# A change to a kernel

A Trainium2 kernel in raw Bass. Each change is traced through the code before it is run; then its result is given, and at the end why.

## The inputs

From the reference program:

~~~python
kernel_name = 'mk_hybrid_d1_jaxref_r4_2da719'
~~~

The reference program's inputs, by name, type and shape:

~~~text
L0_attn_a_x: float32 [2, 2048, 256]
L0_attn_a_qkv_w: float32 [768, 256]
L0_attn_a_proj_w: float32 [256, 256]
L0_attn_a_proj_b: float32 [256]
L0_attn_a_slopes: float32 [16]
L0_attn_b_proj_w: float32 [256, 256]
L0_attn_b_proj_b: float32 [256]
L0_attn_b_wq: float32 [16, 16, 16]
L0_attn_b_wk: float32 [16, 16, 16]
L0_ffn_w_router: float32 [256]
L0_ffn_W1: float32 [256, 1024]
L0_ffn_b1: float32 [1024]
L0_ffn_W2: float32 [1024, 256]
L0_ffn_b2: float32 [256]
~~~

## The kernel

This version passes the check below. Parts that the changes do not touch are left out, as marked.

~~~python
import math
from contextlib import ExitStack, contextmanager
import numpy as np
import concourse.bass as bass
from concourse import mybir
F32 = mybir.dt.float32
BF16 = mybir.dt.bfloat16
I32 = mybir.dt.int32
U32 = mybir.dt.uint32
ALU = mybir.AluOpType
ACT = mybir.ActivationFunctionType
AX = mybir.AxisListType
P = 128
BATCH, SEQ, DM = 2, 2048, 256
TOK = BATCH * SEQ
NT = TOK // P
HEADS, HD = 16, 16
DH = DM // P
# ... lines 19 to 21 left out
CHUNK = 512
NCHUNK = TOK // CHUNK
EPS = 1e-5
Q_PARTS = (0, 0, 0, 1, 1, 2)
# ... lines 26 to 29 left out
UNIT_Q = 2048
QC = UNIT_Q // CHUNK
VW = 32
GROUP = 3
P_SLOTS = 4
# ... lines 35 to 40 left out
def transpose_steps(pe, act, src, dst, ident, psum, tiles, src_ready, copied, done):
    steps = [(quad, half) for quad in range(tiles // 4) for half in range(DH)]
    def on_pe():
        for n, (quad, half) in enumerate(steps):
# ... lines 45 to 48 left out
            for j in range(4):
                last = pe.matmul(psum[:, n % 4, P * j:P * (j + 1)],
                                 src[:, 4 * quad + j, P * half:P * (half + 1)], ident[:, :],
                                 is_transpose=True, start=True, stop=True)
            last.then_inc(done, 1)
    def on_act():
        for n, (quad, half) in enumerate(steps):
# ... lines 56 to 60 left out
def semaphores(nc, phase):
    taken = []
    def sem(name):
        taken.append(nc.alloc_semaphore(f"{phase}_{name}"))
        return taken[-1]
    yield sem
    nc.clear_and_free_semaphores(taken)
# ... lines 68 to 106 stand in the diff
        def _(pe):
            on_pe, _, _ = transpose_steps(pe, None, hs, hT, sh.ident, psum, NT, hs_ready, copied, transposed)
# ... lines 109 to 118 stand in the diff
    for part in range(3):
        dst = scratch[8 * rt:8 * rt + 8, HD * part:HD * (part + 1), SEQ * b:SEQ * (b + 1)]
        eng.dma_start(dst, buf[:, part, :]).then_inc(stored, 16)
def load_queries(eng, dst, part_of, loaded):
    for part in range(3):
        at, times = HD * Q_PARTS.index(part), Q_PARTS.count(part)
        rows = part_of(part)
        eng.dma_start(dst[at:at + HD * times, :], rows.unsqueeze(0).to_broadcast([times] + list(rows.shape))).then_inc(loaded, 16)
def load_keys(eng, dst, rows_of, loaded):
    at = 0
    for n in (3, 2, 1):
        eng.dma_start(dst[at:at + HD * n, :], rows_of(n)).then_inc(loaded, 16)
        at += HD * n
HALVES_SWAPPED = [HD * (i // HD) + (i + HD // 2) % HD for i in range(32)]
def project(nc, sh, name, hT, q_dram, k_dram, rotary):
# ... lines 134 to 138 left out
    with ExitStack() as ctx:
        sb = lambda n, s, d: ctx.enter_context(nc.sbuf_tensor(f"{name}_{n}", s, d))
        sem = ctx.enter_context(semaphores(nc, name))
# ... lines 142 to 173 left out
        block = ctx.enter_context(nc.Block())
# ... lines 175 to 209 left out
        def _(pe):
            pe.wait_ge(loaded, 32)
            if not rotary:
                for n in range(2 * NCHUNK):
# ... lines 214 to 216 left out
                    for a in range(DH):
                        last = pe.matmul(proj[:, n % 4, :], wv[:, a, P * rt:P * (rt + 1)],
# ... lines 219 to 336 left out
FAR_AT = [0, 0, 4, 12]
FAR = 24
SHIFT, NEAR_SHIFT, FAR_SHIFT = 16.0, 44.0, 40.0
LEAST, MOST, MOST_BEFORE = 1e-8, 1e30, 1e20
def attention(nc, sh, name, q_dram, k_dram, keys, scale, distance=False):
    NK = keys // P
    TILES = [(kt, qc) for kt in range(NK) for qc in range(QC)]
    SIZES = groups_of(len(TILES))
    G = len(SIZES)
# ... lines 346 to 358 left out
    with ExitStack() as ctx:
        sb = lambda n, s, d: ctx.enter_context(nc.sbuf_tensor(f"{name}_{n}", s, d))
        sem = ctx.enter_context(semaphores(nc, name))
        Q = sb("Q", [rows_q, 2, UNIT_Q], BF16)
        K = sb("K", [rows_q, 2, keys], BF16)
# ... lines 364 to 370 left out
        S = ctx.enter_context(nc.psum_tensor(f"{name}_S", [P, 2, GROUP, CHUNK], F32))
        O = ctx.enter_context(nc.psum_tensor(f"{name}_O", [P, 2, CHUNK], F32))
        loaded = [sem("loaded0"), sem("loaded1")]
        scored, exped, weighed, used = sem("scored"), sem("exped"), sem("weighed"), sem("used")
        v_ready, out_copied, turned, inverted, normed = (
# ... lines 376 to 381 stand in the diff
        FILLS = 4 if distance else 2
        def load(sp, h, u):
            cols = slice(UNIT_Q * u, UNIT_Q * (u + 1))
            k_cols = cols if keys == SEQ else slice(0, keys)
            load_queries(sp, Q[:, u, :], lambda part: q_dram[h, HD * part:HD * (part + 1), cols], loaded[u])
            load_keys(sp, K[:, u, :], lambda n: k_dram[h, 0:HD * n, k_cols], loaded[u])
            if distance:
# ... lines 389 to 391 left out
            def _(sp):
                for u in range(2):
                    load(sp, 0, u)
            if distance:
                @block.scalar
                def _(act):
                    for h in range(HEADS):
                        act.activation(near[:, h, :], sh.near_d[:], ACT.Exp, bias=sh.shift[:, 1:2],
                                       scale=sh.slope8[:, h:h + 1])
                        act.activation(far[:, h, :], sh.far_d[:], ACT.Exp, bias=sh.shift[:, 2:3],
                                       scale=sh.slope8[:, h:h + 1])
            @block.gpsimd
            def _(pool):
                pool.memset(V[:], 0.0).then_inc(filled, 1)
                pool.wait_ge(filled, 1)
                pool.memset(V[:, :, :, HD:HD + 1], 1.0).then_inc(filled, 1)
                if distance:
                    pool.memset(VF[:], 0.0).then_inc(filled, 1)
                    pool.wait_ge(filled, 3)
                    pool.memset(VF[:, :, :, HD + 1:HD + 2], 1.0).then_inc(filled, 1)
                pool.wait_ge(filled, FILLS)
                if not distance:
                    for u in range(2):
                        pool.tensor_copy(V[:, u, :, 0:HD], sh.V[:, 0:NK, 0:HD]).then_inc(v_ready, 1)
            @block.vector
            def _(dve):
                if distance:
                    dve.memset(K[ROWS:rows_q, :, :], 1.0)
                dve.memset(sh.within[:], 1.0).then_inc(guarded, 1)
                dve.memset(inv[:], 0.0).then_inc(used, P_SLOTS)
                dve.memset(sums[:], 0.0).then_inc(normed, CREDIT)
        block = ctx.enter_context(nc.Block())
        out_v = sh.attn[:, :, :].rearrange("p (u j a) (h d) -> p u a j h d", u=2, j=4, d=HD)
        @block.sync
        def _(sp):
            with sp.Fori(0, HEADS - 1) as i:
                h = sp.snap(i + 1)
                frees = [sp.snap(i * G2 + G * (u + 1)) for u in range(2)]
                for u in range(2):
                    sp.wait_ge(scored, frees[u])
                    load(sp, h, u)
        def scores(pe, i, gg, first):
# ... lines 434 to 438 left out
            for n, (kt, qc) in enumerate(tiles_of(g)):
                r = rows_q if before(kt, qc) else ROWS
                last = pe.matmul(S[:, gg % 2, n, :], K[0:r, u, P * kt:P * (kt + 1)],
                                 Q[0:r, u, CHUNK * qc:CHUNK * (qc + 1)], start=True, stop=True)
            last.then_inc(scored, 1)
        def weigh(pe, i, gg):
# ... lines 445 to 448 left out
            pe.wait_ge(exped, i * G2 + gg + 1)
# ... lines 450 to 453 left out
            for n, (kt, qc) in enumerate(tiles_of(g)):
                v = VF[:, u, FAR_AT[qc] + kt, :] if before(kt, qc) else V[:, u, kt, :]
                last = pe.matmul(O[32 * qc:32 * (qc + 1), u, :], v, probs[:, gg % P_SLOTS, n, :],
                                 start=kt == 0, stop=kt == NK - 1, skip_group_check=True)
            last.then_inc(used, 1)
        def turn(pe, i, u):
            pe.wait_ge(out_copied, i * 2 + u + 1)
            for a in range(4):
                last = pe.matmul(O[:, u, P * a:P * (a + 1)], sums[:, u, P * a:P * (a + 1)], sh.ident[:, :],
                                 is_transpose=True, start=True, stop=True, skip_group_check=True)
# ... lines 464 to 470 stand in the diff
                        scores(pe, i, ahead, False)
# ... lines 472 to 485 stand in the diff
                for gg in range(G2):
                    n = SIZES[gg % G]
                    act.wait_ge(scored, i * G2 + gg + 1)
                    act.wait_ge(used, i * G2 + gg + 1)
                    act.activation(probs[:, gg % P_SLOTS, 0:n, :], S[:, gg % 2, 0:n, :], ACT.Exp,
                                   bias=sh.shift[:, 0:1], scale=scale).then_inc(exped, 1)
        @block.vector
        def _(dve):
            def copy_out(i, u):
                dve.wait_ge(used, i * G2 + G * (u + 1) + P_SLOTS)
                dve.tensor_copy(sums[:, u, :], O[:, u, :]).then_inc(out_copied, 1)
            def normalise(i, u):
                dve.wait_ge(turned, i * 2 + u + 1)
                turned_sums = O[:, u, :].rearrange("p (a j w) -> p a j w", a=4, j=4)
                dve.reciprocal(inv[:, u, :, :].rearrange("p a j -> p a j"), turned_sums[:, :, :, HD]).then_inc(inverted, 1)
                dve.wait_ge(inverted, i * 2 + u + 1)
                def within(column, limit, op):
                    dve.scalar_tensor_tensor(out=sh.within[:, :, :], in0=turned_sums[:, :, :, column], scalar=limit,
                                             in1=sh.within[:, :, :], op0=op, op1=ALU.mult).then_inc(guarded, 1)
# ... lines 505 to 509 left out
                if distance:
# ... lines 511 to 513 left out
                for a in range(4):
                    last = dve.tensor_tensor(out_v[:, u, a, :, i, :], turned_sums[:, a, :, 0:HD], inv_b[:, a],
                                             ALU.mult)
                last.then_inc(normed, 1)
# ... lines 518 to 524 stand in the diff
                        if diagonal(kt, qc):
                            dve.wait_ge(exped, i * G2 + gg + 1)
                            a = kt % QC
                            p = probs[:, gg % P_SLOTS, n, P * a:]
# ... lines 529 to 547 stand in the diff
                def values(i, u):
                    src = sh.V[:, NK * u:NK * (u + 1), :].rearrange("p t (h d) -> p t h d", d=HD)
                    pool.tensor_copy(V[:, u, :, 0:HD], src[:, :, i, :])
                    for qc in range(1, QC):
                        at, n = FAR_AT[qc], QC * qc
                        f = far[:, i, at:at + n].unsqueeze(2)
                        pool.tensor_tensor(VF[:, u, at:at + n, 0:HD], src[:, 0:n, i, :],
                                           f.to_broadcast([P, n, HD]), ALU.mult)
                    pool.tensor_copy(VF[:, u, :, HD:HD + 1], far[:, i, :].unsqueeze(2)).then_inc(v_ready, 1)
                for u in range(2):
                    values(0, u)
                with pool.Fori(1, HEADS) as i:
                    for u in range(2):
                        pool.wait_ge(used, (i - 1) * G2 + G * (u + 1) + P_SLOTS)
                        values(i, u)
def guard(nc, sh, name, distance):
    with ExitStack() as ctx:
        sb = lambda n, s, d: ctx.enter_context(nc.sbuf_tensor(f"{name}_{n}", s, d))
# ... lines 566 to 568 left out
        sem = ctx.enter_context(semaphores(nc, name))
        reduced, step = sem("reduced"), sem("step")
        block = ctx.enter_context(nc.Block())
        @block.vector
        def _(dve):
            dve.tensor_reduce(least[:, 0:1], sh.within[:, :, :], AX.XY, ALU.min).then_inc(step, 1)
            dve.wait_ge(step, 1)
            if distance:
                dve.tensor_reduce(least[:, 1:2], sh.slope8[:, :], AX.X, ALU.min).then_inc(step, 1)
                dve.wait_ge(step, 2)
                dve.scalar_tensor_tensor(out=outside[:], in0=least[:, 1:2], scalar=0.0, in1=least[:, 0:1],
                                         op0=ALU.is_ge, op1=ALU.mult).then_inc(step, 1)
                dve.wait_ge(step, 3)
                dve.tensor_scalar(outside[:], outside[:], -1.0, 1.0, ALU.mult, ALU.add).then_inc(step, 1)
            else:
                dve.tensor_scalar(outside[:], least[:, 0:1], -1.0, 1.0, ALU.mult, ALU.add).then_inc(step, 1)
            dve.wait_ge(reduced, 1)
            dve.tensor_copy(sh.flag[:], anywhere[0:1, :]).then_inc(step, 1)
            dve.wait_ge(step, 5 if distance else 3)
        @block.gpsimd
        def _(pool):
            pool.wait_ge(step, 4 if distance else 2)
            pool.partition_all_reduce(anywhere[:, :], outside[:, :], P, bass.bass_isa.ReduceOp.max).then_inc(reduced, 1)
def general_attention(nc, sh, name, q_dram, k_dram, keys, scale, distance):
# ... lines 593 to 595 left out
    with ExitStack() as ctx:
        sb = lambda n, s, d: ctx.enter_context(nc.sbuf_tensor(f"{name}_{n}", s, d))
        Q = sb("Q", [ROWS, P], BF16)
        K = sb("K", [ROWS, keys], BF16)
        L = sb("L", [P, keys], F32)
# ... lines 601 to 605 left out
        S = ctx.enter_context(nc.psum_tensor(f"{name}_S", [P, 4, CHUNK], F32))
        T = ctx.enter_context(nc.psum_tensor(f"{name}_T", [P, 2, CHUNK], F32))
        O = ctx.enter_context(nc.psum_tensor(f"{name}_O", [P, CHUNK], F32))
        sem = ctx.enter_context(semaphores(nc, name))
        loaded, scored, biased, taken, maxed, exped = (
            sem("loaded"), sem("scored"), sem("biased"), sem("taken"), sem("maxed"), sem("exped"))
        turned, copied, weighed, inverted, finished, table = (
            sem("turned"), sem("copied"), sem("weighed"), sem("inverted"), sem("finished"), sem("table"))
        with nc.Block() as block:
            @block.vector
            def _(dve):
                dve.memset(inv[:], 0.0).then_inc(finished, 1)
        block = ctx.enter_context(nc.Block())
        out_v = sh.attn[:, :, :].rearrange("p (u t) (h d) -> p u t h d", u=2, d=HD)
        v_v = sh.V[:, :, :].rearrange("p (u t) (h d) -> p u t h d", u=2, d=HD)
        def rounds(eng, body, before=None):
# ... lines 622 to 632 left out
        def _(sp):
            q_v = q_dram.rearrange("h r (u t n) -> h r u t n", u=2, n=P)
            k_v = k_dram.rearrange("h r (u n) -> h r u n", u=2)
            def load(h, u, qt, n):
                free = sp.snap(n + 1)
                sp.wait_ge(finished, free)
                load_queries(sp, Q, lambda part: q_v[h, HD * part:HD * (part + 1), u, qt, :], loaded)
                load_keys(sp, K, lambda m: k_v[h, 0:HD * m, u, :] if keys == SEQ else k_dram[h, 0:HD * m, :], loaded)
            rounds(sp, load)
        @block.tensor
        def _(pe):
            def round_(h, u, qt, n):
                pe.wait_ge(loaded, n * 96 + 96)
                for half in range(NHALF):
                    if half:
                        pe.wait_ge(taken, n * NHALF + half)
                    for j in range(4):
                        at = UNIT_Q * half + CHUNK * j
                        last = pe.matmul(S[:, j, :], Q[:, :], K[:, at:at + CHUNK], start=True, stop=True)
                    last.then_inc(scored, 1)
                pe.wait_ge(exped, n + 1)
                def weigh(quad):
                    pe.wait_ge(copied, n * NQUAD + quad + 1)
                    for j in range(4):
                        kt = 4 * quad + j
                        v = v_v[:, u, kt, h, :] if keys == SEQ else v_v[:, kt // QT, kt % QT, h, :]
                        last = pe.matmul(O[:, 0:HD], probsT[:, quad % 2, P * j:P * (j + 1)], v,
                                         start=kt == 0, stop=kt == keys // P - 1)
                    last.then_inc(weighed, 1)
                for quad in range(NQUAD):
                    for j in range(4):
                        at = CHUNK * quad + P * j
                        last = pe.matmul(T[:, quad % 2, P * j:P * (j + 1)], L[:, at:at + P], sh.ident[:, :],
                                         is_transpose=True, start=True, stop=True)
# ... lines 667 to 672 left out
        def _(act):
            def round_(h, u, qt, n):
                act.wait_ge(maxed, n + 1)
                act.activation(L[:, :], L[:, :], ACT.Exp, bias=neg_max[:, :], accum_out=total[:, :]).then_inc(exped, 1)
                for quad in range(NQUAD):
                    act.wait_ge(turned, n * NQUAD + quad + 1)
                    if quad >= 2:
                        act.wait_ge(weighed, n * NQUAD + quad - 1)
                    act.activation(probsT[:, quad % 2, :], T[:, quad % 2, :], ACT.Copy).then_inc(copied, 1)
            rounds(act, round_)
        @block.vector
        def _(dve):
# ... lines 685 to 710 left out
            rounds(dve, round_, (lambda: dve.wait_ge(table, 2)) if distance else None)
        if distance:
            @block.gpsimd
            def _(pool):
                flag = pool.value_load(sh.flag[0:1, 0:1], min_val=0, max_val=1)
                with pool.If(flag > 0):
                    pool.iota(ahead[:, :], pattern=[[1, 2 * SEQ]], base=-SEQ, channel_multiplier=-1,
                              allow_small_or_imprecise_dtypes=True).then_inc(table, 1)
                    pool.wait_ge(table, 1)
                    pool.tensor_scalar(ahead[:, :], ahead[:, :], 0.0, None, ALU.min).then_inc(table, 1)
                with pool.Else():
                    pass
def project_out(nc, sh):
    with ExitStack() as ctx:
        sb = lambda n, s, d: ctx.enter_context(nc.sbuf_tensor("po_" + n, s, d))
        sem = ctx.enter_context(semaphores(nc, "po_"))
        w = sb("w", [P, DH, DM], F32)
        bias = sb("bias", [P, DM], F32)
        T = sb("T", [P, DH, TOK], F32)
        psum = ctx.enter_context(nc.psum_tensor("po_ps", [P, 4, CHUNK], F32))
# ... lines 731 to 736 stand in the diff
        def _(sp):
            sp.dma_start(w[:], sh.dram["wo"].rearrange("(a p) n -> p a n", p=P)).then_inc(loaded, 16)
            sp.dma_start(bias[:], sh.dram["bo"].rearrange("(o n) -> o n", o=1).to_broadcast([P, DM])).then_inc(loaded, 16)
        @block.tensor
        def _(pe):
            on_pe, _, steps = transpose_steps(pe, None, sh.attn, T, sh.ident, psum, NT, lambda e, q: None,
                                              copied, transposed)
            on_pe()
            pe.wait_ge(loaded, 32)
            for t in range(NT):
                if t % 4 == 0:
                    pe.wait_ge(copied, 2 * (t // 4 + 1))
                if t >= 4:
                    pe.wait_ge(added, t - 3)
                for a in range(DH):
                    last = pe.matmul(acc[:, t % 4, 0:DM], T[:, a, P * t:P * (t + 1)], w[:, a, :],
                                     start=a == 0, stop=a == DH - 1)
                last.then_inc(done, 1)
        @block.scalar
        def _(act):
            _, on_act, _ = transpose_steps(None, act, sh.attn, T, sh.ident, psum, NT, None, copied, transposed)
            on_act()
        @block.gpsimd
        def _(pool):
            pool.wait_ge(loaded, 32)
            for t in range(NT):
                pool.tensor_tensor(sh.x[:, t, :], sh.x[:, t, :], bias[:], ALU.add).then_inc(biased, 1)
        @block.vector
        def _(dve):
            for t in range(NT):
# ... lines 767 to 784 stand in the diff
    HALF = BT // 2
    NF = FF // P
    BC = KEEP // CHUNK
    CT = CHUNK // P
    TURNS = DH * KT // 4
    with ExitStack() as ctx:
        sb = lambda n, s, d: ctx.enter_context(nc.sbuf_tensor(f"{name}_{n}", s, d))
        pb = lambda n, s: ctx.enter_context(nc.psum_tensor(f"{name}_{n}", s, F32))
        sem = ctx.enter_context(semaphores(nc, name))
        w_router = sb("w_router", [P, DM], F32)
        w1 = sb("w1", [P, DH, FF], F32)
# ... lines 796 to 803 stand in the diff
        hs = sb("hs", [P, NT, DM], F32)
        prod = sb("prod", [P, 2, DM], F32)
        scores = sb("scores", [P, NT], F32)
        gate = sb("gate", [P, NT], F32)
        scoresT = sb("scoresT", [BT, BATCH, P], F32)
        all_scores = sb("all_scores", [P, BATCH, SEQ], F32)
        compared = sb("compared", [P, 2, SEQ], BF16)
        tied = sb("tied", [P, 2, P], F32)
        counts = sb("counts", [P, NT, 3], F32)
        rank = sb("rank", [P, NT], F32)
        out_of = sb("out_of", [P, NT], F32)
        index = sb("index", [P, NT], U32)
        kept = sb("kept", [P, BATCH, KT, DM], F32)
        keptT = sb("keptT", [P, DH, KEEP], F32)
        hidden = sb("hidden", [P, 2, NF, CHUNK], F32)
        gathered = sb("gathered", [P, NT, DM], F32)
# ... lines 820 to 828 stand in the diff
        scattered = [sem(f"scattered{b}") for b in range(BATCH)]
        kept_loaded = [sem(f"kept_loaded{b}") for b in range(BATCH)]
        filled, drained, downed, biased = sem("filled"), sem("drained"), sem("downed"), sem("biased")
        stored = [sem(f"stored{b}") for b in range(BATCH)]
        gather_cleared = sem("gather_cleared")
        gathered_sem = [sem(f"gathered{n}") for n in range(2 * BATCH)]
# ... lines 835 to 840 stand in the diff
            sp.dma_start(w1[:], sh.dram["w1"].rearrange("(a p) n -> p a n", p=P)).then_inc(w1_loaded, 16)
            sp.dma_start(b1[:], sh.dram["b1"]).then_inc(w1_loaded, 16)
            sp.dma_start(w2[:], sh.dram["w2"].rearrange("(f p) n -> p f n", p=P)).then_inc(w2_loaded, 16)
            sp.dma_start(b2[:], sh.dram["b2"].rearrange("(o n) -> o n", o=1).to_broadcast([P, DM])).then_inc(w2_loaded, 16)
            def spread_scores(b):
                flat = sh.dram["scores"][SEQ * b:SEQ * (b + 1)]
                sp.wait_ge(scores_copied, b + 1)
                sp.dma_start(flat.rearrange("(t p) -> t p", p=P), scoresT[:, b, :]).then_inc(written[b], 16)
                sp.wait_ge(written[b], 16)
                sp.dma_start(all_scores[:, b, :], flat.rearrange("(o n) -> o n", o=1).to_broadcast([P, SEQ])).then_inc(spread[b], 16)
            def load_kept(b):
                sp.wait_ge(scattered[b], 16 * BT)
                sp.dma_start(kept[:, b, :, :], sh.dram[f"kept{b}"].rearrange("(s p) n -> p s n", p=P)).then_inc(kept_loaded[b], 16)
            def store_updates(b):
                sp.wait_ge(biased, KT * (b + 1))
                sp.dma_start(sh.dram[f"update{b}"].rearrange("(s p) n -> p s n", p=P), kept[:, b, :, :]).then_inc(stored[b], 16)
# ... lines 857 to 861 left out
            if last_layer:
                out_v = sh.dram["out"].rearrange("(t p) c -> p t c", p=P)
                for g in range(2 * BATCH):
                    tiles = slice(HALF * g, HALF * (g + 1))
                    sp.wait_ge(updated, HALF * (g + 1))
                    sp.dma_start(out_v[:, tiles, :], sh.x[:, tiles, :]).then_inc(out_done, 16)
                sp.wait_ge(out_done, 2 * BATCH * 16)
            for b in range(BATCH):
# ... lines 870 to 892 stand in the diff
                    dve.wait_ge(hs_done, t + 1)
                    if t >= 2:
                        dve.wait_ge(scored, t - 1)
                    dve.tensor_tensor_reduce(out=prod[:, t % 2, :], in0=hs[:, t, :], in1=w_router[:, :],
                                             scale=1.0, scalar=0.0, op0=ALU.mult, op1=ALU.add,
# ... lines 898 to 929 stand in the diff
                dve.tensor_tensor(sh.x[:, tiles, :], sh.x[:, tiles, :], hs[:, tiles, :], ALU.add).then_inc(summed, 1)
            def add_bias(c):
                for n in range(CT * c, CT * (c + 1)):
                    dve.wait_ge(downed, n + 1)
                    dve.tensor_tensor(kept[:, n // KT, n % KT, :], down[:, n % 4, 0:DM], b2[:], ALU.add).then_inc(biased, 1)
            def update(g):
                dve.wait_ge(gathered_sem[g], HALF * 16)
# ... lines 937 to 954 stand in the diff
            sum_batch(0)
            dve.wait_ge(spread[1], 16)
# ... lines 957 to 965 left out
            dve.wait_ge(gated, 1)
            dve.wait_ge(summed, 2)
# ... lines 968 to 982 stand in the diff
                return up[:, n % 4, :]
            def turn_kept(b):
                pe.wait_ge(kept_loaded[b], 16)
                for k in range(TURNS):
                    n = BANKS_B * b + k
                    out = bank(n)
                    a, first = k % DH, 4 * (k // DH)
                    for j in range(4):
                        last = pe.matmul(out[:, P * j:P * (j + 1)], kept[:, b, first + j, P * a:P * (a + 1)],
                                         sh.ident[:, :], is_transpose=True, start=True, stop=True)
                    last.then_inc(filled, 1)
                pe.wait_ge(drained, BANKS_B * b + TURNS)
            def up_chunk(c):
                b, at = c // BC, CHUNK * (c % BC)
                for f in range(NF):
                    out = bank(BANKS_B * b + TURNS + NF * (c % BC) + f)
                    for a in range(DH):
                        last = pe.matmul(out, w1[:, a, P * f:P * (f + 1)], keptT[:, a, at:at + CHUNK],
                                         start=a == 0, stop=a == DH - 1)
                    last.then_inc(filled, 1)
            def down_chunk(c):
                b = c // BC
                pe.wait_ge(drained, BANKS_B * b + TURNS + NF * (c % BC + 1))
                for n in range(CT * c, CT * (c + 1)):
                    if n >= 4:
                        pe.wait_ge(biased, n - 3)
                    for f in range(NF):
                        last = pe.matmul(down[:, n % 4, 0:DM], hidden[:, c % 2, f, P * (n % CT):P * (n % CT + 1)],
                                         w2[:, f, :], start=f == 0, stop=f == NF - 1)
# ... lines 1012 to 1018 stand in the diff
                    up_chunk(c)
                for c in range(BC * b, BC * (b + 1)):
# ... lines 1021 to 1030 stand in the diff
                    n = BANKS_B * b + k
                    a, first = k % DH, 4 * (k // DH)
                    act.wait_ge(filled, n + 1)
                    act.activation(keptT[:, a, P * first:P * (first + 4)], up[:, n % 4, :], ACT.Copy).then_inc(drained, 1)
# ... lines 1035 to 1041 left out
                                       bias=b1[:, f:f + 1]).then_inc(drained, 1)
                if b == 0:
                    act.wait_ge(scored, NT)
# ... lines 1045 to 1050 stand in the diff
                    pool.wait_ge(indexed, g + 1)
                    for t in range(HALF * g, HALF * (g + 1)):
                        pool.indirect_dma_start(
                            out=sh.dram[f"kept{b}"], out_offset=bass.IndirectOffsetOnAxis(index[:, t:t + 1], 0),
                            in_=hs[:, t, :], in_offset=None, bounds_check=KEEP - 1,
                            oob_is_err=False).then_inc(scattered[b], 16)
            pool.wait_ge(gather_cleared, 1)
            for b in range(BATCH):
                pool.wait_ge(stored[b], 16)
                for g in range(2 * b, 2 * b + 2):
                    for t in range(HALF * g, HALF * (g + 1)):
                        pool.indirect_dma_start(
                            out=gathered[:, t, :], out_offset=None, in_=sh.dram[f"update{b}"],
                            in_offset=bass.IndirectOffsetOnAxis(index[:, t:t + 1], 0), bounds_check=KEEP - 1,
# ... lines 1065 to 1070 stand in the diff
    with ExitStack() as ctx:
        sb = lambda n, s, d: ctx.enter_context(nc.sbuf_tensor(n, s, d))
        sh.x = sb("x", [P, NT, DM], F32)
        sh.ident = sb("ident_sb", [P, P], F32)
# ... lines 1075 to 1094 stand in the diff
                    sh.near_d = actx.enter_context(nc.sbuf_tensor("near_d", [P, CHUNK], F32))
                    sh.far_d = actx.enter_context(nc.sbuf_tensor("far_d", [P, FAR], F32))
                sh.V = actx.enter_context(nc.sbuf_tensor(f"V{layer}", [P, NT, DM], F32))
                with nc.sbuf_tensor(f"hT{layer}", [P, DH, TOK], F32) as hT:
                    with nc.sbuf_tensor(f"h{layer}", [P, NT, DM], F32) as h:
# ... lines 1100 to 1120 left out
def lay_out(v):
# ... lines 1122 to 1144 left out
    for r, name in enumerate(("wq", "wk")):
        for h in range(HEADS):
            at = HD * (h % 8)
# ... lines 1148 to 1160 left out
    dram = {n: nc.dram_tensor("in_" + n, list(arrays[n].shape), mybir.dt.from_np(arrays[n].dtype),
                              kind="ExternalInput").ap() for n in INPUTS}
    dram["out"] = nc.dram_tensor("out_0", [TOK, DM], F32, kind="ExternalOutput").ap()
    for n, (shape, dt) in SCRATCH.items():
        dram[n] = nc.dram_tensor("scratch_" + n, shape, dt).ap()
# ... lines 1166 to 1174 left out
~~~

## The check

Each version is built for the chip and then run in the instruction-level simulator with its race detector on. The run must end, and the outputs must be finite and agree with the reference within bounds. A version can fail by a data race, a semaphore race, a deadlock, NaN or inf, wrong values, a read of memory that it has not written, or a refusal by the build. The simulator fills memory that was never written with NaN and refuses most reads of bytes that still belong to an earlier tile.

## Change 1, to the kernel above

~~~diff
--- before.py
+++ after.py
@@ -68,39 +68,32 @@
     nc.all_engine_barrier()
 class Shared:
     pass
+def statistics(dve, sh, tiles, stats_done):
+    for t in tiles:
+        dve.bn_stats(sh.stats[:, t, :], sh.x[:, t, :]).then_inc(stats_done, 1)
+    dve.wait_ge(stats_done, tiles.stop)
+    for t in tiles:
+        dve.bn_aggr(sh.mv[:, t, :], sh.stats[:, t, :])
 def layer_norm(nc, sh, name, hs, hT):
-    GT = 8
     with ExitStack() as ctx:
         sb = lambda n, s, d: ctx.enter_context(nc.sbuf_tensor(f"{name}_{n}", s, d))
         sem = ctx.enter_context(semaphores(nc, name))
-        stats = sb("stats", [P, NT, 6], F32)
-        mv = sb("mv", [P, NT, 2], F32)
         var = sb("var", [P, NT], F32)
         std = sb("std", [P, NT], F32)
         rstd = sb("rstd", [P, NT], F32)
         psum = ctx.enter_context(nc.psum_tensor(f"{name}_ps", [P, 4, CHUNK], F32))
-        stats_done, mv_done, var_done, std_done = sem("stats"), sem("mv"), sem("var"), sem("std")
+        var_done, std_done = sem("var"), sem("std")
         rstd_done, hs_done, copied, transposed = sem("rstd"), sem("hs"), sem("copied"), sem("tr")
         block = ctx.enter_context(nc.Block())
         @block.vector
         def _(dve):
-            for g in range(NT // GT):
-                span = slice(GT * g, GT * (g + 1))
-                for t in range(GT * g, GT * (g + 1)):
-                    dve.bn_stats(stats[:, t, :], sh.x[:, t, :]).then_inc(stats_done, 1)
-                dve.wait_ge(stats_done, GT * (g + 1))
-                for t in range(GT * g, GT * (g + 1)):
-                    dve.bn_aggr(mv[:, t, :], stats[:, t, :]).then_inc(mv_done, 1)
-                dve.wait_ge(mv_done, GT * (g + 1))
-                dve.tensor_scalar(var[:, span], mv[:, span, 1], EPS, None, ALU.add).then_inc(var_done, 1)
-            for g in range(NT // GT):
-                span = slice(GT * g, GT * (g + 1))
-                dve.wait_ge(std_done, g + 1)
-                dve.reciprocal(rstd[:, span], std[:, span]).then_inc(rstd_done, 1)
-                dve.wait_ge(rstd_done, g + 1)
-                for t in range(GT * g, GT * (g + 1)):
-                    dve.tensor_scalar(hs[:, t, :], sh.x[:, t, :], mv[:, t, 0:1], rstd[:, t:t + 1],
-                                      ALU.subtract, ALU.mult).then_inc(hs_done, 1)
+            dve.tensor_scalar(var[:], sh.mv[:, :, 1], EPS, None, ALU.add).then_inc(var_done, 1)
+            dve.wait_ge(std_done, 1)
+            dve.reciprocal(rstd[:], std[:]).then_inc(rstd_done, 1)
+            dve.wait_ge(rstd_done, 1)
+            for t in range(NT):
+                dve.tensor_scalar(hs[:, t, :], sh.x[:, t, :], sh.mv[:, t, 0:1], rstd[:, t:t + 1],
+                                  ALU.subtract, ALU.mult).then_inc(hs_done, 1)
         def hs_ready(pe, quad):
             pe.wait_ge(hs_done, 4 * (quad + 1))
         @block.tensor
@@ -109,10 +102,8 @@
             on_pe()
         @block.scalar
         def _(act):
-            for g in range(NT // GT):
-                span = slice(GT * g, GT * (g + 1))
-                act.wait_ge(var_done, g + 1)
-                act.activation(std[:, span], var[:, span], ACT.Sqrt).then_inc(std_done, 1)
+            act.wait_ge(var_done, 1)
+            act.activation(std[:], var[:], ACT.Sqrt).then_inc(std_done, 1)
             _, on_act, _ = transpose_steps(None, act, hs, hT, sh.ident, psum, NT, hs_ready, copied, transposed)
             on_act()
 def store_parts(eng, scratch, rt, b, buf, stored):
@@ -376,6 +367,7 @@
             sem("v_ready"), sem("out_copied"), sem("turned"), sem("inverted"), sem("normed"))
         filled, v_copied = sem("filled"), sem("v_copied")
         guarded = sem("guarded")
+        TURN_AT, COPY_AT = 6, 1
         LOADS = 16 * (7 if distance else 6)
         GUARDS = 3 if distance else 2
         CREDIT = 2
@@ -464,7 +456,7 @@
             last.then_inc(turned, 1)
         @block.tensor
         def _(pe):
-            def head(i, last):
+            def head(i, first, last):
                 for gg in range(G2):
                     ahead = gg + LEAD
                     if ahead < G2:
@@ -472,14 +464,17 @@
                     elif not last:
                         scores(pe, i + 1, ahead - G2, False)
                     weigh(pe, i, gg)
-                    if gg == G + 6:
+                    if gg == TURN_AT and not first:
+                        turn(pe, i - 1, 1)
+                    if gg == G + TURN_AT:
                         turn(pe, i, 0)
-                turn(pe, i, 1)
             for gg in range(LEAD):
                 scores(pe, 0, gg, True)
-            with pe.Fori(0, HEADS - 1) as i:
-                head(i, False)
-            head(HEADS - 1, True)
+            head(0, True, False)
+            with pe.Fori(1, HEADS - 1) as i:
+                head(i, False, False)
+            head(HEADS - 1, False, True)
+            turn(pe, HEADS - 1, 1)
         @block.scalar
         def _(act):
             with act.Fori(0, HEADS) as i:
@@ -518,7 +513,7 @@
             def next_values(i, u):
                 src = sh.V[:, :, :].rearrange("p t (h d) -> p t h d", d=HD)
                 dve.tensor_scalar(V[:, u, :, 0:HD], src[:, :, i + 1, :], 1.0, None, ALU.mult).then_inc(v_ready, 1)
-            def head(i, last):
+            def head(i, first, last):
                 for gg in range(G2):
                     u, g = gg // G, gg % G
                     for n, (kt, qc) in enumerate(tiles_of(g)):
@@ -529,19 +524,24 @@
                             dve.scalar_tensor_tensor(out=p, in0=p, scalar=math.exp(-NEAR_SHIFT),
                                                      in1=near[:, i, 0:CHUNK - P * a], op0=ALU.mult,
                                                      op1=ALU.mult).then_inc(weighed, 1)
-                    if gg == G:
+                    if gg == COPY_AT and not first:
+                        copy_out(i - 1, 1)
+                        if not distance:
+                            next_values(i - 1, 1)
+                    if gg == TURN_AT + 1 and not first:
+                        normalise(i - 1, 1)
+                    if gg == G + COPY_AT:
                         copy_out(i, 0)
                         if not distance and not last:
                             next_values(i, 0)
-                    if gg == G + 7:
+                    if gg == G + TURN_AT + 1:
                         normalise(i, 0)
-                copy_out(i, 1)
-                if not distance and not last:
-                    next_values(i, 1)
-                normalise(i, 1)
-            with dve.Fori(0, HEADS - 1) as i:
-                head(i, False)
-            head(HEADS - 1, True)
+            head(0, True, False)
+            with dve.Fori(1, HEADS - 1) as i:
+                head(i, False, False)
+            head(HEADS - 1, False, True)
+            copy_out(HEADS - 1, 1)
+            normalise(HEADS - 1, 1)
         if distance:
             @block.gpsimd
             def _(pool):
@@ -731,6 +731,7 @@
         acc = ctx.enter_context(nc.psum_tensor("po_acc", [P, 4, CHUNK], F32))
         loaded, copied, transposed, done, added, biased = (
             sem("loaded"), sem("copied"), sem("transposed"), sem("done"), sem("added"), sem("biased"))
+        stats_done = sem("stats_done")
         block = ctx.enter_context(nc.Block())
         on_pe, on_act, steps = None, None, None
         @block.sync
@@ -767,18 +768,23 @@
                 dve.wait_ge(done, t + 1)
                 dve.wait_ge(biased, t + 1)
                 dve.tensor_tensor(sh.x[:, t, :], sh.x[:, t, :], acc[:, t % 4, 0:DM], ALU.add).then_inc(added, 1)
+                if t % 4 == 3:
+                    dve.wait_ge(added, t + 1)
+                    statistics(dve, sh, range(t - 3, t + 1), stats_done)
 def add_attention(nc, sh):
     with semaphores(nc, "aa") as sem:
-        added = sem("added")
+        added, stats_done = sem("added"), sem("stats_done")
+        half = NT // 2
         with nc.Block() as block:
             @block.vector
             def _(dve):
-                half = NT // 2
                 for n in range(2):
                     tiles = slice(half * n, half * (n + 1))
                     dve.tensor_tensor(sh.x[:, tiles, :], sh.x[:, tiles, :], sh.attn[:, tiles, :],
                                       ALU.add).then_inc(added, 1)
-                dve.wait_ge(added, 2)
+                for n in range(2):
+                    dve.wait_ge(added, n + 1)
+                    statistics(dve, sh, range(half * n, half * (n + 1)), stats_done)
 def feed_forward(nc, sh, name, last_layer):
     BT = NT // BATCH
     KT = KEEP // P
@@ -796,8 +802,6 @@
         w2 = sb("w2", [P, NF, DM], F32)
         b1 = sb("b1", [P, NF], F32)
         b2 = sb("b2", [P, DM], F32)
-        stats = sb("stats", [P, NT, 6], F32)
-        mv = sb("mv", [P, NT, 2], F32)
         var = sb("var", [P, NT], F32)
         std = sb("std", [P, NT], F32)
         rstd = sb("rstd", [P, NT], F32)
@@ -820,9 +824,10 @@
         up = pb("up", [P, 4, CHUNK])
         down = pb("down", [P, 4, CHUNK])
         router_loaded, w1_loaded, w2_loaded = sem("router_loaded"), sem("w1_loaded"), sem("w2_loaded")
-        stats_done, mv_done, var_done, std_done = sem("stats_done"), sem("mv_done"), sem("var_done"), sem("std_done")
+        stats_done, var_done, std_done = sem("stats_done"), sem("var_done"), sem("std_done")
         rstd_done, hs_done, scored = sem("rstd_done"), sem("hs_done"), sem("scored")
         turned, scores_copied, counts_cleared = sem("turned"), sem("scores_copied"), sem("counts_cleared")
+        passed = sem("passed")
         written = [sem(f"written{b}") for b in range(BATCH)]
         spread = [sem(f"spread{b}") for b in range(BATCH)]
         counted, ranked, indexed = sem("counted"), sem("ranked"), sem("indexed")
@@ -835,6 +840,9 @@
         gated, summed, updated, out_done = sem("gated"), sem("summed"), sem("updated"), sem("out_done")
         block = ctx.enter_context(nc.Block())
         BANKS_B = TURNS + BC * NF
+        COUNTED = [2 * t + max(t - BT - 1, 0) for t in range(NT + 1)]
+        RANKED = [0, 3, 6, 8, 10]
+        BEHIND = DM + P
         @block.sync
         def _(sp):
             sp.dma_start(w_router[:], sh.dram["wr"].rearrange("(o n) -> o n", o=1).to_broadcast([P, DM])).then_inc(router_loaded, 16)
@@ -870,23 +878,9 @@
                 sp.wait_ge(stored[b], 16)
         @block.vector
         def _(dve):
-            def statistics(b):
-                tiles = range(BT * b, BT * (b + 1))
-                for t in tiles:
-                    dve.bn_stats(stats[:, t, :], sh.x[:, t, :]).then_inc(stats_done, 1)
-                dve.wait_ge(stats_done, BT * (b + 1))
-                for t in tiles:
-                    dve.bn_aggr(mv[:, t, :], stats[:, t, :]).then_inc(mv_done, 1)
-                dve.wait_ge(mv_done, BT * (b + 1))
-                span = slice(BT * b, BT * (b + 1))
-                dve.tensor_scalar(var[:, span], mv[:, span, 1], EPS, None, ALU.add).then_inc(var_done, 1)
             def normalise(b):
-                span = slice(BT * b, BT * (b + 1))
-                dve.wait_ge(std_done, b + 1)
-                dve.reciprocal(rstd[:, span], std[:, span]).then_inc(rstd_done, 1)
-                dve.wait_ge(rstd_done, b + 1)
                 for t in range(BT * b, BT * (b + 1)):
-                    dve.tensor_scalar(hs[:, t, :], sh.x[:, t, :], mv[:, t, 0:1], rstd[:, t:t + 1],
+                    dve.tensor_scalar(hs[:, t, :], sh.x[:, t, :], sh.mv[:, t, 0:1], rstd[:, t:t + 1],
                                       ALU.subtract, ALU.mult).then_inc(hs_done, 1)
             def score(b):
                 for t in range(BT * b, BT * (b + 1)):
@@ -898,32 +892,41 @@
                                              accum_out=scores[:, t:t + 1]).then_inc(scored, 1)
             def copy_scores(b):
                 dve.wait_ge(turned, b + 1)
-                dve.tensor_copy(scoresT[:, b, :], down[0:BT, b, 0:P]).then_inc(scores_copied, 1)
+                dve.tensor_copy(scoresT[:, b, :], down[0:BT, b, DM:DM + P]).then_inc(scores_copied, 1)
+            def higher(t, at):
+                b = t // BT
+                dve.tensor_scalar(compared[:, t % 2, at:SEQ], all_scores[:, b, at:SEQ], scores[:, t:t + 1], None,
+                                  ALU.is_gt, ALU.add, accum_out=counts[:, t, 1:2]).then_inc(counted, 1)
+            def ties(t, at):
+                dve.scalar_tensor_tensor(out=tied[:, t % 2, :], in0=all_scores[:, t // BT, at:at + P],
+                                         scalar=scores[:, t:t + 1], in1=sh.earlier[:], op0=ALU.is_equal,
+                                         op1=ALU.mult, accum_out=counts[:, t, 2:3]).then_inc(counted, 1)
             def count(t):
                 b, at = t // BT, P * (t % BT)
-                own, mine = all_scores[:, b, :], scores[:, t:t + 1]
                 if t >= 2:
-                    dve.wait_ge(counted, 3 * (t - 1))
-                if at:
-                    dve.tensor_scalar(compared[:, t % 2, 0:at], own[:, 0:at], mine, None, ALU.is_ge, ALU.add,
-                                      accum_out=counts[:, t, 0:1]).then_inc(counted, 1)
-                else:
-                    dve.memset(compared[:, t % 2, 0:1], 0.0).then_inc(counted, 1)
-                    dve.wait_ge(counted, 3 * t + 1)
-                dve.tensor_scalar(compared[:, t % 2, at:SEQ], own[:, at:SEQ], mine, None, ALU.is_gt, ALU.add,
-                                  accum_out=counts[:, t, 1:2]).then_inc(counted, 1)
-                dve.scalar_tensor_tensor(out=tied[:, t % 2, :], in0=own[:, at:at + P], scalar=mine,
-                                         in1=sh.earlier[:], op0=ALU.is_equal, op1=ALU.mult,
-                                         accum_out=counts[:, t, 2:3]).then_inc(counted, 1)
+                    dve.wait_ge(counted, COUNTED[t - 1])
+                    if b == 0:
+                        dve.wait_ge(passed, t - 1)
+                if b and at:
+                    dve.tensor_scalar(compared[:, t % 2, 0:at], all_scores[:, b, 0:at], scores[:, t:t + 1], None,
+                                      ALU.is_ge, ALU.add, accum_out=counts[:, t, 0:1]).then_inc(counted, 1)
+                higher(t, at)
+                ties(t, at)
             def rank_half(g):
                 tiles = slice(HALF * g, HALF * (g + 1))
                 for t in range(HALF * g, HALF * (g + 1)):
                     count(t)
-                dve.wait_ge(counted, 3 * HALF * (g + 1))
+                dve.wait_ge(counted, COUNTED[HALF * (g + 1)])
                 dve.tensor_reduce(rank[:, tiles], counts[:, tiles, :], AX.X, ALU.add).then_inc(ranked, 1)
-                dve.wait_ge(ranked, 2 * g + 1)
+                if g < 2:
+                    first = max(HALF * g, 1)
+                    dve.wait_ge(ranked, RANKED[g] + 1)
+                    dve.wait_ge(passed, min(HALF * (g + 1) - 1, BT - 1))
+                    dve.tensor_tensor(rank[:, first:tiles.stop], rank[:, first:tiles.stop],
+                                      down[:, 0, BEHIND + first:BEHIND + tiles.stop], ALU.subtract).then_inc(ranked, 1)
+                dve.wait_ge(ranked, RANKED[g + 1] - 1)
                 dve.tensor_scalar(out_of[:, tiles], rank[:, tiles], float(KEEP), float(16 * SLOTS), ALU.is_ge, ALU.mult).then_inc(ranked, 1)
-                dve.wait_ge(ranked, 2 * g + 2)
+                dve.wait_ge(ranked, RANKED[g + 1])
                 dve.tensor_tensor(index[:, tiles], rank[:, tiles], out_of[:, tiles], ALU.add).then_inc(indexed, 1)
             def sum_batch(b):
                 tiles = slice(BT * b, BT * (b + 1))
@@ -937,18 +940,19 @@
                 for t in range(HALF * g, HALF * (g + 1)):
                     dve.scalar_tensor_tensor(out=sh.x[:, t, :], in0=gathered[:, t, :], scalar=gate[:, t:t + 1],
                                              in1=sh.x[:, t, :], op0=ALU.mult, op1=ALU.add).then_inc(updated, 1)
-            dve.memset(counts[:], 0.0).then_inc(counts_cleared, 1)
-            statistics(0)
+            dve.tensor_scalar(var[:], sh.mv[:, :, 1], EPS, None, ALU.add).then_inc(var_done, 1)
+            dve.wait_ge(std_done, 1)
+            dve.reciprocal(rstd[:], std[:]).then_inc(rstd_done, 1)
+            dve.wait_ge(rstd_done, 1)
             normalise(0)
             dve.wait_ge(router_loaded, 16)
             score(0)
             copy_scores(0)
-            statistics(1)
-            dve.wait_ge(counts_cleared, 1)
+            normalise(1)
+            dve.wait_ge(counts_cleared, 1 + BT)
             dve.wait_ge(spread[0], 16)
             rank_half(0)
             rank_half(1)
-            normalise(1)
             score(1)
             copy_scores(1)
             dve.wait_ge(hs_done, NT)
@@ -968,15 +972,30 @@
             update(0)
             update(1)
             add_bias(3)
-            update(2)
-            update(3)
+            if not last_layer:
+                dve.wait_ge(updated, BT)
+                statistics(dve, sh, range(0, BT), stats_done)
+            for g in (2, 3):
+                update(g)
+                if not last_layer:
+                    dve.wait_ge(updated, HALF * (g + 1))
+                    statistics(dve, sh, range(HALF * g, HALF * (g + 1)), stats_done)
             dve.wait_ge(updated, NT)
         @block.tensor
         def _(pe):
-            for b in range(BATCH):
+            def turn_scores(b):
                 pe.wait_ge(scored, BT * (b + 1))
-                pe.matmul(down[0:BT, b, 0:P], scores[:, BT * b:BT * (b + 1)], sh.ident[:, :], is_transpose=True,
-                          start=True, stop=True).then_inc(turned, 1)
+                pe.matmul(down[0:BT, b, DM:DM + P], scores[:, BT * b:BT * (b + 1)], sh.ident[:, :],
+                          is_transpose=True, start=True, stop=True).then_inc(turned, 1)
+            turn_scores(0)
+            for t in range(BT - 1):
+                pe.wait_ge(counted, COUNTED[t + 1] - 1)
+                for later in range(t + 1, BT):
+                    last = pe.matmul(down[:, 0, BEHIND + later:BEHIND + later + 1],
+                                     compared[:, t % 2, P * later:P * (later + 1)], sh.ones[:, :],
+                                     start=t == 0, stop=t == later - 1, skip_group_check=True)
+                last.then_inc(passed, 1)
+            turn_scores(1)
             def bank(n):
                 if n >= 4:
                     pe.wait_ge(drained, n - 3)
@@ -1012,7 +1031,6 @@
                     last.then_inc(downed, 1)
             pe.wait_ge(w1_loaded, 32)
             pe.wait_ge(w2_loaded, 32)
-            pe.wait_ge(scores_copied, BATCH)
             for b in range(BATCH):
                 turn_kept(b)
                 for c in range(BC * b, BC * (b + 1)):
@@ -1021,10 +1039,8 @@
                     down_chunk(c)
         @block.scalar
         def _(act):
-            for b in range(BATCH):
-                span = slice(BT * b, BT * (b + 1))
-                act.wait_ge(var_done, b + 1)
-                act.activation(std[:, span], var[:, span], ACT.Sqrt).then_inc(std_done, 1)
+            act.wait_ge(var_done, 1)
+            act.activation(std[:], var[:], ACT.Sqrt).then_inc(std_done, 1)
             act.wait_ge(w1_loaded, 32)
             for b in range(BATCH):
                 for k in range(TURNS):
@@ -1045,6 +1061,10 @@
                     act.activation(gate[:], scores[:], ACT.Sigmoid).then_inc(gated, 1)
         @block.gpsimd
         def _(pool):
+            pool.memset(counts[:], 0.0).then_inc(counts_cleared, 1)
+            pool.wait_ge(counts_cleared, 1)
+            for t in range(BT):
+                pool.memset(counts[:, t, 0:1], float(P * t)).then_inc(counts_cleared, 1)
             pool.memset(gathered[:], 0.0).then_inc(gather_cleared, 1)
             for b in range(BATCH):
                 for g in range(2 * b, 2 * b + 2):
@@ -1065,6 +1085,30 @@
                             oob_is_err=False).then_inc(gathered_sem[g], 16)
 INPUTS = ["x", "wqk", "wv", "cos", "sin", "slopes", "near_d", "far_d", "back", "wo", "bo",
           "wb", "bb", "bb_col", "wqk_heads", "wr", "w1", "b1", "w2", "b2", "ident", "earlier"]
+def load_tokens(nc, sh):
+    PARTS = 4
+    with semaphores(nc, "load") as sem:
+        part_loaded = [sem(f"part_loaded{n}") for n in range(PARTS)]
+        constants_loaded, stats_done = sem("constants_loaded"), sem("stats_done")
+        tiles = [range(NT // PARTS * n, NT // PARTS * (n + 1)) for n in range(PARTS)]
+        with nc.Block() as block:
+            @block.sync
+            def _(sp):
+                x_v = sh.dram["x"].rearrange("(t p) c -> p t c", p=P)
+                for n in range(PARTS):
+                    span = slice(tiles[n].start, tiles[n].stop)
+                    sp.dma_start(sh.x[:, span, :], x_v[:, span, :]).then_inc(part_loaded[n], 16)
+                sp.dma_start(sh.ident[:], sh.dram["ident"]).then_inc(constants_loaded, 16)
+                sp.dma_start(sh.earlier[:], sh.dram["earlier"]).then_inc(constants_loaded, 16)
+                sp.wait_ge(constants_loaded, 32)
+            @block.vector
+            def _(dve):
+                for n, value in enumerate((-SHIFT, NEAR_SHIFT, FAR_SHIFT)):
+                    dve.memset(sh.shift[:, n:n + 1], value)
+                dve.memset(sh.ones[:], 1.0)
+                for n in range(PARTS):
+                    dve.wait_ge(part_loaded[n], 16)
+                    statistics(dve, sh, tiles[n], stats_done)
 def build(nc, dram, stop_after=99):
     sh = Shared()
     sh.dram = dram
@@ -1075,20 +1119,12 @@
         sh.earlier = sb("earlier_sb", [P, P], F32)
         sh.slope8 = sb("slope8", [P, HEADS], F32)
         sh.shift = sb("shift", [P, 3], F32)
+        sh.stats = sb("stats", [P, NT, 6], F32)
+        sh.mv = sb("mv", [P, NT, 2], F32)
+        sh.ones = sb("ones", [P, 1], BF16)
         sh.within = sb("within", [P, 4, 4], F32)
         sh.flag = sb("flag", [1, 1], I32)
-        x_loaded = ctx.enter_context(nc.semaphore("x_loaded"))
-        with nc.Block() as block:
-            @block.sync
-            def _(sp):
-                sp.dma_start(sh.x[:], dram["x"].rearrange("(t p) c -> p t c", p=P)).then_inc(x_loaded, 16)
-                sp.dma_start(sh.ident[:], dram["ident"]).then_inc(x_loaded, 16)
-                sp.dma_start(sh.earlier[:], dram["earlier"]).then_inc(x_loaded, 16)
-                sp.wait_ge(x_loaded, 48)
-            @block.vector
-            def _(dve):
-                for n, value in enumerate((-SHIFT, NEAR_SHIFT, FAR_SHIFT)):
-                    dve.memset(sh.shift[:, n:n + 1], value)
+        load_tokens(nc, sh)
         for layer in range(2):
             with ExitStack() as actx:
                 if layer == 0:
~~~

### Trace

1. Hunks in order.
- `statistics` is added. `layer_norm` loses its stats and reads `sh.mv`; `var`/`std`/`rstd` are computed in one go.
- Attention: `TURN_AT, COPY_AT = 6, 1`. The u=1 turn, copy and normalise move into the next head.
- `project_out` and `add_attention` end with `statistics`.
- `feed_forward`: `passed`, `COUNTED`, `RANKED` and `BEHIND` are new. Scores are transposed into `down[.., DM:DM+P]`. The `is_ge` pass of batch 0 becomes PE column sums in `down[:, 0, BEHIND+..]`. `pe.wait_ge(scores_copied, BATCH)` is removed, and `counts` is preset by gpsimd.
- `load_tokens` and `sh.stats`, `sh.mv`, `sh.ones` are added.

2. Does every reader of `sh.mv` find current data? Layer 0 gets it from `load_tokens`: four parts of 8 tiles, with `stats_done` waits of 8, 16, 24, 32, equal to `tiles.stop`. `project_out` calls `range(t-3, t+1)` after `added >= t+1`, so its waits are 4, 8, … 32. `add_attention` waits for 16, then 32. `feed_forward` waits for 16, 24, 32. Each count matches the `bn_stats` issued so far in that scope. The final `bn_aggr` has no increment; its readers are in a later phase, and `semaphores` ends with `nc.all_engine_barrier()`, while the Block's own ending is unseen. `sh.x` is written before each `bn_stats`, behind `part_loaded`, `added` or `updated`.

3. Attention order. PE increments `turned` in the order (0,0), (0,1), (1,0), …; the new code performs `turn(i-1,1)` at gg=6, `turn(i,0)` at gg=G+6, and `turn(15,1)` last. DVE waits `turned >= i*2+u+1` in the same order. In head 1, `copy_out(0,1)` waits `used >= G2+P_SLOTS`, met when PE finishes head 0; `out_copied` becomes 2, which `turn(0,1)` needs at gg=6. PE reaches gg=6 without any u=1 value, provided the u=0 values are ready, and without `distance` those were supplied at gg=G+1 of the previous head. `next_values(0,1)` runs at gg=1 of head 1, well before PE needs u=1 at gg=G. With SEQ keys there are 64 tiles in groups of 3, so G is 22 and 7 < G. No cycle appears in the printed lines; the wait on `normed` inside `weigh` is left out.

4. `COUNTED` by hand: COUNTED[0]=0, [1]=2, [16]=32, [17]=34, [18]=37, [32]=79. Tiles 0 to 15 give two increments (`higher`, `ties`), tile 16 has at=0 and gives two, and tiles 17 to 31 give three: 34+45=79. Agreed. RANKED steps are 3, 3, 2, 2, matching the extra subtract for g<2. PE waits COUNTED[t+1]-1 = 2t+1, which is `higher(t)`; VectorE is strict FIFO, so `ties(t)` cannot supply it first.

5. Reuse of `compared[:, t%2]`: `count(t)` waits `passed >= t-1`, so PE has finished tile t-2, the slot's former content. For t=16, `rank_half(1)` already waited for `passed >= 15`. The WAR is closed. `ones` and `compared` are both BF16, and 128 columns by one column is a legal matmul into fp32 PSUM. `BEHIND` is 384, so the columns run to 399 of 512, clear of the scores at 256 to 383.

6. `counts[:, t, 0]` is preset to 128t by gpsimd after the zeroing wait; DVE waits `counts_cleared >= 1+BT` = 17. The arithmetic intended: column `later` accumulates, over t < later, how many tokens of tile t score below the token; 128·later minus that is the number of earlier tokens scoring at least as high. The formula is sound if all t contribute.

7. Do they all contribute? The matmul uses `start=t==0, stop=t == later - 1, skip_group_check=True`, and at t=0 the inner loop runs later = 1..15. All 15 outputs are one column each, on all 128 partitions, in bank 0 of `down`. The Trainium skill's PSUM page says that a first matmul clears the written-bits of the whole 2 KiB bank on the quadrants it writes, and that two groups open in one bank and quadrant cannot both use the flag. Run it: later=1 clears the bank and sets column 385's bit; later=2 clears that and sets 386; … later=15 leaves only column 399's bit set.

8. At t=1, later=2..15 run with start False. Columns for later 2 to 14 have clear bits, so they overwrite and set the bit; tile 0's sum is lost. Column 15 adds correctly. From t=2 on, the bits are set and sums add. So later=1 and 15 are right, while 2 to 14 lack tile 0's share. `skip_group_check` does not alter the bits. This occurs on every schedule.

9. Consequence: for tiles 2 to 14 of batch 0, `rank` is too high by the number of tile-0 tokens scoring lower, up to 128. High-scoring tokens therefore get shifted or colliding slots, and some pass KEEP and fall out. The wrong set of tokens is updated. Slots of `kept0` that no token claims are still loaded by `load_kept`; whether the scratch holds finite values is not settled by the printed lines. Such rows stay in their own token rows through the contraction over features, and the gather takes only claimed indices. If the scratch holds finite values, the values that reach `out` are then finite but wrong.

10. Can PE write bank 0 while DVE reads it? `rank_half(0)` waits `passed >= 7`, covering t=0..6. Tile 7's matmuls start at `counted >= 15`, writing columns for later 8 to 15 while DVE reads later 1 to 7 of the same bank. The bytes are disjoint but the bank is shared, and nothing orders the two. The skill calls such an overlap a collision. Whether it overlaps depends on timing. Likewise, with the `scores_copied` wait gone, `down_chunk(0)` n=1 may write bank 1 while `copy_scores(1)` reads columns 256 to 383 of it.

11. Other additions: `sh.stats` is 768 B and `sh.mv` 256 B per partition, against the two removed local pairs, so the net space is small. A few semaphores more or less per phase are harmless.

12. Weighing: steps 7 and 8 give a fault certain on every schedule, a lost partial sum that raises no error itself. Step 10 is a bank conflict that could be reported earlier, but it depends on timing and touches disjoint bytes. Step 9 leaves some room for NaN from unclaimed rows. The forecast is wrong ranks in batch 0, and so wrong values.

Verdict before the run: it gives wrong values (chance of passing: 12 in 100).

### Result

The version failed with a data race.

~~~text
PsumBankConflict: PSUM bank conflict (core 0): DVE READ(ff0_down) and the earlier PE WRITE(ff0_down) both use PSUM bank 4, partitions 0-31, and nothing orders them: the earlier instruction is PE instruction #4637 and engine DVE is only synchronized with PE instructions through #4629.
Prior Instruction I-5213 :  PE Matmult out=[dt.float32@ff0_down_set+399:[[2048, 128], [1, 1]]] in=[dt.bfloat16@ones_set:[[1, 128], [1, 1]], dt.bfloat16@ff0_compared_set+3968:[[4096, 128], [1, 128]]] start_tensor_calc=False stop_tensor_calc=False tile_size=(128, 128) tile_position=(0, 0)  update:S[ff0_passed]++1
Current Instruction I-4791 : DVE TensorTensor wait:S[ff0_passed]>=7 out=[dt.float32@ff0_rank_set+1:[[32, 128], [1, 7]]] in=[dt.float32@ff0_rank_set+1:[[32, 128], [1, 7]], dt.float32@ff0_down_set+385:[[2048, 128], [1, 7]]] op=AluOpType.subtract  update:S[ff0_ranked]++1
~~~

## Trying a fix

Step 10 found it: DVE's subtract, waiting for `passed` >= 7, reads `ff0_down` at 385 while PE's `passed` write at 399 shares bank 4. PE needs `ranked` >= 2 before t=7; `down_chunk(0)` needs the dropped `scores_copied` wait. Step 7's repeated `start` must go too.

~~~diff
--- before.py
+++ after.py
@@ -991,8 +991,10 @@
             for t in range(BT - 1):
                 pe.wait_ge(counted, COUNTED[t + 1] - 1)
+                if t == HALF - 1:
+                    pe.wait_ge(ranked, RANKED[1] - 1)
                 for later in range(t + 1, BT):
                     last = pe.matmul(down[:, 0, BEHIND + later:BEHIND + later + 1],
                                      compared[:, t % 2, P * later:P * (later + 1)], sh.ones[:, :],
-                                     start=t == 0, stop=t == later - 1, skip_group_check=True)
+                                     start=t == 0 and later == 1, stop=t == later - 1, skip_group_check=True)
                 last.then_inc(passed, 1)
             turn_scores(1)
@@ -1023,4 +1025,6 @@
                 b = c // BC
                 pe.wait_ge(drained, BANKS_B * b + TURNS + NF * (c % BC + 1))
+                if c == 0:
+                    pe.wait_ge(scores_copied, BATCH)
                 for n in range(CT * c, CT * (c + 1)):
                     if n >= 4:
~~~

The subtract needs only the seven increments of t=0 to 6, so PE's pause before t=7 closes no cycle, and `rank_half(1)` reads after all fifteen. The restored wait follows `turn_scores(1)`, which feeds it. One `start` clears the bank; the other fourteen columns overwrite at t=0 and then add. The risks are the simulator's handling of groups opened without `start`, and layer 1 code that the first fault kept from running. Chance of passing: 82 in 100.

The patched version passed the check.

The run confirms that the patched lines pass together; it was not made on a chip. PE's pause orders the bank for `rank_half(0)`, so the patch cures the conflict; the overlap of t=7 with that read is given up. The single `start` follows the bits' rule, but no run tested it alone. "`down_chunk(0)` needs the dropped `scores_copied` wait" guesses at left-out lines: an earlier `spread_scores(1)` on sync could already give that order.

## Why change 1 failed

The rule that decides it, from the message and the Trainium skill's PSUM page, is that a bank and quadrant are shared even where the columns differ. That page measures overlapping TensorE writes and VectorE reads there as `PSUM_COLLISION` with wrong reads, so on a chip the subtract could read wrong values if the two overlap. The earlier kernel let VectorE accumulate all three counts straight into `counts` in SBUF, so PE wrote no counts into `down`.

The trace in hindsight. Step 10 found the pair: "The bytes are disjoint but the bank is shared, and nothing orders the two." Step 12 then demoted it because it "depends on timing and touches disjoint bytes". That assumed that the check needs a real overlap. The stated check fails on a data race, and the detector meets this pair in the middle of the run, before any output is compared.

The lost tile-0 sums of steps 7 and 8 follow from the PSUM page, but the failing run stopped before its outputs were compared, so they were not tested. The patched version lacks that fault: its one `start` comes at t=0, later=1, before any other sum in the bank. It also rules out step 10's second suspicion with a `scores_copied` wait in `down_chunk`. Whether that suspicion was real depends on the order of `spread_scores` and `load_kept` in lines that are left out.

To carry over. When one engine uses part of a PSUM bank while another engine still uses that bank, as with column sums read while the matmuls go on, check that the two accesses are ordered or lie in different banks or different quadrants, since disjoint columns do not separate them. An unordered pair found this way fails a race detector before wrong values are compared.
